# A change to a kernel

A Trainium2 kernel in raw Bass. Each change is traced through the code before it is run; then its result is given, and at the end why.

## The inputs

From the reference program:

~~~python
kernel_name = 'mk_perceiver_d2_seqx_r2_b53e89'
~~~

The reference program's inputs, by name, type and shape:

~~~text
x: float32 [32, 32, 512]
ctx_1024: float32 [32, 257, 512]
L0_attn_w_qkv: float32 [1536, 512]
L0_attn_w_proj: float32 [512, 512]
L0_attn_q_norm_w: float32 [32]
L0_attn_k_norm_w: float32 [32]
L0_ffn_gate_w: float32 [512, 32]
L0_ffn_gate_b: float32 [32]
L0_ffn_w1: float32 [32, 512, 2048]
L0_ffn_b1: float32 [32, 2048]
L0_ffn_w2: float32 [32, 2048, 512]
L0_ffn_b2: float32 [32, 512]
L1_xattn_Wq: float32 [512, 512]
L1_xattn_bq: float32 [512]
L1_xattn_Wk: float32 [512, 512]
L1_xattn_bk: float32 [512]
L1_xattn_Wv: float32 [512, 512]
L1_xattn_bv: float32 [512]
L1_xattn_Wo: float32 [512, 512]
L1_xattn_bo: float32 [512]
L1_attn_norm_g: float32 [512]
L1_attn_norm_b: float32 [512]
L1_attn_qw: float32 [512, 512]
L1_attn_kw: float32 [512, 512]
L1_attn_vw: float32 [512, 512]
L1_attn_ow: float32 [512, 512]
L1_attn_ob: float32 [512]
L1_attn_ffn_norm_g: float32 [512]
L1_attn_ffn_norm_b: float32 [512]
L1_attn_w1: float32 [1024, 512]
L1_attn_b1: float32 [1024]
L1_attn_w2: float32 [512, 1024]
L1_attn_b2: float32 [512]
L1_ffn_w_freq_real: float32 [512, 512]
L1_ffn_w_freq_imag: float32 [512, 512]
L1_ffn_bias: float32 [512]
~~~

## The kernel

This version passes the check below. Parts that the changes do not touch are left out, as marked.

~~~python
import numpy as np
from contextlib import ExitStack
import concourse.bass as bass
from concourse import mybir
B, T, D = 32, 32, 512
S = 257
P = 128
NT = B * T // P
HD = D // 2 + 1
NB = P // T
H, DH = 16, 32
HG, HQ = 4, 4
KD = D // P
SC = 86
SJ = 3
SL = S - 2 * SC
E, F = 32, 2048
CAP = 77
CAPP = 96
FT = F // P
F2 = 2 * D
FT2 = F2 // P
BIGROW = 4096.0
LN_EPS, RMS_EPS, GN_EPS = 1e-5, 1e-6, 1e-5
fp32 = mybir.dt.float32
u32 = mybir.dt.uint32
ALU = mybir.AluOpType
ACT = mybir.ActivationFunctionType
AX = mybir.AxisListType
class Steps:
    def __init__(self, eng, sem):
        self.eng, self.sem, self.base, self.per, self.i, self.k = eng, sem, 0, 0, None, 0
    def loop(self, i, per, first):
        self.base += self.k - first * per
        self.i, self.per, self.k = i, per, 0
    def leave(self, end):
        assert self.k == self.per, f"the loop's turn has {self.k} steps, not {self.per}"
        self.base += end * self.per
        self.i, self.k = None, 0
    def step(self, ins):
        ins.then_inc(self.sem, 1)
        self.k += 1
        at = self.base + self.k
        self.eng.wait_ge(self.sem, at if self.i is None else self.i * self.per + at)
def weave(main, side, after):
    left = list(after)
    for n, _ in enumerate(main):
        while left and left[0] == n:
            left.pop(0)
            next(side, None)
    assert not left, left
    for _ in side:
        raise AssertionError("a piece is left")
def run(stage):
    for _ in stage:
        pass
def interleave(order, **stages):
    for key in order:
        if key in stages:
            next(stages[key], None)
    for key, stage in stages.items():
        for _ in stage:
            raise AssertionError(f"a piece of {key} is left")
def perceiver_kernel(nc, x, ctx, ctxT, wqkv0T, wproj0T, qkw, qkw_sw, cosT, sinS, gate_w, gate_b,
# ... lines 65 to 68 left out
    with ExitStack() as st:
        def sem(name):
            return st.enter_context(nc.semaphore(name))
        WORDS = 53160
        arena = st.enter_context(nc.sbuf_tensor("arena", [P, WORDS], fp32))
        ps = st.enter_context(nc.psum_tensor("ps", [P, 8, 512], fp32))
        uidx = st.enter_context(nc.sbuf_tensor("uidx", [P, 2, 2, NT], u32))
        def view(off, *dims):
            n = int(np.prod(dims))
            assert off + n <= WORDS, (off, dims)
            a = arena[:, off:off + n]
            if len(dims) == 2:
                a = a.rearrange("p (a b) -> p a b", a=dims[0])
            if len(dims) == 3:
                a = a.rearrange("p (a b c) -> p a b c", a=dims[0], b=dims[1])
            if len(dims) == 4:
                a = a.rearrange("p (a b c d) -> p a b c d", a=dims[0], b=dims[1], c=dims[2])
            return a
        class Region:
            def __init__(self, off, size):
                self.at, self.end = off, off + size
            def take(self, *dims):
                n = int(np.prod(dims))
                assert self.at + n <= self.end, (dims, self.at + n - self.end)
                self.at += n
                return view(self.at - n, *dims)
# ... lines 95 to 98 left out
        id_sb, tri_sb, ones_sb, gones_sb = (keep.take(P) for _ in range(4))
# ... lines 100 to 108 left out
        RW = KD * F
        ring_off = [[keep.at + (2 * a + b) * RW for b in range(2)] for a in range(2)]
        w1_sb = [view(ring_off[s][0], KD, F) for s in range(2)]
        w2_sb = [view(ring_off[s][1], FT, D) for s in range(2)]
        work_off = keep.at + 4 * RW
        work_size = WORDS - work_off
        rA = Region(ring_off[1][0], RW)
        wqkv0_sb, wproj0_sb = rA.take(KD, 3 * D), rA.take(KD, D)
        rA = Region(ring_off[1][1], RW)
        ctx_sb = rA.take(NB, SJ, D)
        rA.take(2 * DH)
        CW, SW = rA.take(2, DH), rA.take(2, DH)
        cos_sb, sin_sb, qkw_sb, qkws_sb = rA.take(DH), rA.take(DH), rA.take(2, DH), rA.take(2, DH)
        W = Region(work_off, work_size)
        ctxT_sb = W.take(NB, KD, S)
        zeros = W.take(4, D)
        rA = Region(ring_off[0][0], 2 * RW)
        g_sb, hA, hTA = rA.take(S), rA.take(S), rA.take(SJ, P)
        qkn, ropeA, ropeB, qkr, sq = (rA.take(2 * H, DH) for _ in range(5))
        ms, rs = rA.take(2 * H), rA.take(2 * H)
        xn0, xnT0, xn1 = rA.take(D), rA.take(KD, P), rA.take(D)
        qT = rA.take(HG, P)
        Kbd = rA.take(NB, HG, P)
        vA = rA.take(D)
        sA, pA, pT = rA.take(H, T), rA.take(H, T), rA.take(H, T)
        mxA, sumA, rsA = rA.take(H), rA.take(H), rA.take(H)
        PTb = rA.take(H, P)
        oTA = rA.take(KD, P)
        rM = Region(ring_off[1][1], RW)
        Wr_sb, Wi_sb = rM.take(KD, D), rM.take(KD, D)
        C_sb, S_sb = rM.take(KD, HD), rM.take(KD, HD)
        rM = Region(ring_off[1][0], RW)
        ATr, ATi, tmpM = rM.take(KD, D), rM.take(KD, D), rM.take(2, HD)
        W = Region(work_off, work_size)
        prob, t_a, t_b, oh1, oh2, cnt = (W.take(NT, E) for _ in range(6))
        off_sb = W.take(NT, E)
        pm1, pm2, rv1, rv2, rv3 = (W.take(NT) for _ in range(5))
        kk, pos, val, gidx, sidx = (W.take(2, NT) for _ in range(5))
        W = Region(work_off, work_size)
        hT = [W.take(FT, CAP) for _ in range(2)]
        xeT = [W.take(KD, CAPP) for _ in range(2)]
        y_sb = [W.take(D) for _ in range(2)]
        b2_sb = [W.take(D) for _ in range(2)]
        xe_sb = [W.take(D) for _ in range(2)]
        yg = view(ring_off[1][0], 2 * NT, D)
        rC = Region(ring_off[0][0], RW)
        WkT_sb, WvT_sb, WqT_sb, WoT_sb = (rC.take(KD, D) for _ in range(4))
        rC = Region(ring_off[0][1], RW)
        wqkv1_sb, ow_sb = rC.take(KD, 3 * D), rC.take(KD, D)
        rC = Region(ring_off[1][0], RW)
        fw1_sb, fw2_sb = rC.take(KD, F2), rC.take(FT2, D)
        W = Region(work_off, work_size)
        ctxT_c = W.take(2, KD, SC * SJ)
        PTd = W.take(H, P)
        Qbd1 = PTd.rearrange("p (b g) t -> p b g t", b=NB)
        bv_sb, bo_sb, ob_sb, fb2_sb, fbias_sb = (W.take(D) for _ in range(5))
        decay_sb = W.take(H, T)
        gng_sb, gnb_sb, fng_sb, fnb_sb = (W.take(KD) for _ in range(4))
        fb1_sb = W.take(FT2)
        gs, gvar = W.take(2 * H), W.take(H)
        gm, g2, grs = (W.take(H) for _ in range(3))
        ssq, nrm = W.take(2), W.take(2)
        rC = Region(ring_off[1][1], RW)
        Qbd = rC.take(NB, HG, P)
        v_c, P_c, PT_c, kT_c = rC.take(SJ, D), rC.take(HG, S), rC.take(SJ, HG * P), rC.take(KD, S)
        mxc, nmx, smc, rsc = (rC.take(HG) for _ in range(4))
        oTc = rC.take(D)
        rC = Region(NT * D, NT * D)
        r1, t1, x2 = (rC.take(D) for _ in range(3))
        qTs = t1.rearrange("p (k t) -> p k t", k=KD)
        qk1 = rC.take(2, D)
        hT2 = qk1.rearrange("p a (f t) -> p (a f) t", t=P)
        kT1, v1 = rC.take(KD, P), rC.take(D)
        oT1 = v1
        consts_in, x_in, dft_in, wA_in, wC_in, b1_in = (sem(n) for n in (
            "consts_in", "x_in", "dft_in", "wA_in", "wC_in", "b1_in"))
        x0_in, id_in = sem("x0_in"), sem("id_in")
        pads_zero, zeros_set, xe_zeroed, half_set = (sem(n) for n in ("pads_zero", "zeros_set", "xe_zeroed", "half_set"))
        dve_step, act_step = sem("dve_step"), sem("act_step")
        at_ps, at_tmp, at_sb, m_ps, m_tmp, m_sb = (sem(n) for n in (
# ... lines 189 to 200 left out
        w1_in, w2_in, b2_in, xe_in, y_stored = ([sem(f"{n}{s}") for s in range(2)] for n in (
            "w1_in", "w2_in", "b2_in", "xe_in", "y_stored"))
        xeT_ps, xeT_rdy, h_ps, hb_rdy, hT_rdy, y_ps, y_rdy = (sem(n) for n in (
            "xeT_ps", "xeT_rdy", "h_ps", "hb_rdy", "hT_rdy", "y_ps", "y_rdy"))
        gathered, gathered0, moe_added, wK_in, wF_in = (sem(n) for n in ("gathered", "gathered0", "moe_added", "wK_in", "wF_in"))
        ctxc_in = [sem(f"ctxc_in{s}") for s in range(2)]
        q_ps, Qbd_rdy, k_ps, k_ev, sc_ps, nmx_rdy, exp_c, pn_rdy, v_ps, v_ev, pt_ps, pt_ev, pv_ps, oT_c = (
            sem(n) for n in ("q_ps", "Qbd_rdy", "k_ps", "k_ev", "sc_ps", "nmx_rdy", "exp_c", "pn_rdy",
                             "v_ps", "v_ev", "pt_ps", "pt_ev", "pv_ps", "oT_c"))
        wo_ps, gs_rdy, gst_ps, gv_rdy, grs_rdy = (sem(n) for n in (
            "wo_ps", "gs_rdy", "gst_ps", "gv_rdy", "grs_rdy"))
        qkv1_ps, ssq_rdy, ssc_rdy, nrm_rdy, v1_rdy, q1_rdy, k1_rdy, qkT1_ps, qkT1_rdy, st_ps, PTd_rdy = (
            sem(n) for n in ("qkv1_ps", "ssq_rdy", "ssc_rdy", "nrm_rdy", "v1_rdy", "q1_rdy", "k1_rdy",
                             "qkT1_ps", "qkT1_rdy", "st_ps", "PTd_rdy"))
        oT1_ps, oT1_rdy, ow_ps, f1_ps, f1_rdy, f2_ps, spec_ps, out_rdy, stored = (sem(n) for n in (
            "oT1_ps", "oT1_rdy", "ow_ps", "f1_ps", "f1_rdy", "f2_ps", "spec_ps", "out_rdy", "stored"))
        SCALE = DH ** -0.5
        N_CONST = 7
        WA, WK, WC, WF = 6, 3, 16, 2
        q4 = [slice(32 * q, 32 * q + 32) for q in range(4)]
        HB = 4
        NHB = FT // HB
        PLAN_A = "agzawwgagzgagzaa"
        PLAN_C = [0, 2, 4, 5, 8, 10, 11, 13, 15, 17, 19, 20, 21, 23, 25, 26, 27, 29]
        N_TAIL = 15
        def bS(g): return g
        def bV(j): return (4, 0, 1)[j]
        def bT(j): return (2, 3, 4)[j]
        def bK(m): return m
        bPV = 4
        def rows(ap):
            return ap.rearrange("(k p) n -> p k n", p=P)
        def wait(eng, s, value):
            if not (isinstance(value, int) and value <= 0):
                eng.wait_ge(s, value)
        def first_at(eng, i, tile, s, value):
            if isinstance(i, int) and i == tile:
                eng.wait_ge(s, value)
        def chain(*stages):
            for stage in stages:
                yield from stage
        def phase_a(eng, gated, scored, attended, routed, spectral, my, per):
            run(gated(0))
# ... lines 244 to 253 left out
            run(routed(NT - 1))
        def phase_c(eng, head, cross, tail, my, per, keys0=None):
            run(head(0))
            if keys0 is not None:
                keys0()
            weave(cross(0, True), head(1), PLAN_C[N_TAIL:])
            with eng.Fori(1, NT - 1) as i:
                if my is not None:
                    my.loop(i, per, 1)
                weave(cross(i, True), chain(tail(i - 1), head(i + 1)), PLAN_C)
            if my is not None:
                my.leave(NT - 1)
            weave(cross(NT - 1, False), tail(NT - 2), PLAN_C[:N_TAIL])
            run(tail(NT - 1))
        block = st.enter_context(nc.Block())
        @block.sync
        def _(sp):
            sp.dma_start(x_sb[:, 0, :], x[0:P, :]).then_inc(x0_in, 16)
            sp.dma_start(id_sb, ident).then_inc(id_in, 16)
            def load_ctxT(i):
                for b in range(NB):
                    sp.dma_start(ctxT_sb[:, b, :, 0:S],
                                 ctxT[NB * i + b].rearrange("k p s -> p k s")).then_inc(ctxT_in, 16)
            def load_ctx(i):
                for b in range(NB):
                    sp.dma_start(ctx_sb[0:SC, b, 0:2, :],
                                 ctx[NB * i + b, 0:2 * SC, :].rearrange("(j p) d -> p j d", p=SC)
                                 ).then_inc(ctx_in, 16)
                    sp.dma_start(ctx_sb[0:SL, b, 2, :], ctx[NB * i + b, 2 * SC:S, :]).then_inc(ctx_in, 16)
            load_ctxT(0)
            load_ctx(0)
# ... lines 285 to 294 left out
            for e in range(0, E, 4):
                sp.dma_start(xe_dram[e * CAP:(e + 4) * CAP, :].rearrange("(e c) d -> c e d", c=CAP),
                             zeros[0:CAP, :, :]).then_inc(xe_zeroed, 16)
            with sp.Fori(1, NT) as i:
                sp.wait_ge(x1_ps, i)
# ... lines 300 to 305 left out
            def load_expert(e, s, i):
                def after(sm, value):
                    wait(sp, sm, value)
                after(h_ps, NHB * (e - 1))
                sp.dma_start(w1_sb[s], rows(w1[e])).then_inc(w1_in[s], 16)
                after(y_ps, e - 1)
                sp.dma_start(w2_sb[s], rows(w2[e])).then_inc(w2_in[s], 16)
            def load_rows(e, s):
                wait(sp, xeT_ps, e - 1)
                sp.dma_start(xe_sb[s][0:CAP, :], xe_dram[bass.ts(e, CAP), :]).then_inc(xe_in[s], 16)
                wait(sp, y_rdy, e - 1)
                sp.dma_start(b2_sb[s][0:CAP, :],
                             b2[bass.ts(e, 1), :].rearrange("a d -> (a d)").partition_broadcast(CAP)
                             ).then_inc(b2_in[s], 16)
            sp.wait_ge(gate_ps, NT)
# ... lines 321 to 324 left out
            sp.wait_ge(m_sb, 2 * KD)
            load_expert(1, 1, 0)
            with sp.Fori(1, E // 2) as i:
                for s in range(2):
                    load_expert(2 * i + s, s, i)
                    load_rows(2 * i + s, s)
            def load_c(sm, *pairs):
                for dst, src in pairs:
                    sp.dma_start(dst, src).then_inc(sm, 16)
            sp.wait_ge(h_ps, NHB * (E - 1))
            load_c(wK_in, (WkT_sb, rows(WkT)), (bk_sb, bk), (bq_sb, bq))
            load_c(wC_in, (WvT_sb, rows(WvT)), (WqT_sb, rows(WqT)), (WoT_sb, rows(WoT)))
            sp.wait_ge(y_ps, E - 1)
            load_c(wC_in, (wqkv1_sb, rows(wqkv1T)), (ow_sb, rows(owT)))
            def load_ctxc(bb, s):
                sp.dma_start(ctxT_c[:, s, :, 0:S], ctxT[bb].rearrange("k p s -> p k s")).then_inc(ctxc_in[s], 16)
            load_ctxc(0, 0)
            for s in range(2):
                sp.wait_ge(y_stored[s], 16 * (E // 2))
            load_ctxc(1, 1)
            load_c(wC_in, (bv_sb, bv.partition_broadcast(P)), (bo_sb, bo.partition_broadcast(P)),
                   (gng_sb, gng), (gnb_sb, gnb), (decay_sb, decay), (ob_sb, ob.partition_broadcast(P)),
                   (fng_sb, fng), (fnb_sb, fnb), (fb1_sb, fb1), (fb2_sb, fb2.partition_broadcast(P)),
                   (fbias_sb, fbias.partition_broadcast(P)))
            sp.wait_ge(moe_added, 2 * NT)
            load_c(wF_in, (fw1_sb, rows(fw1T)), (fw2_sb, rows(fw2T)))
            def tile_c(i, more):
                for b in range(2, NB):
                    sp.wait_ge(v_ps, SJ * (NB * i + (b - 1)))
                    load_ctxc(NB * i + b, b % 2)
                if more:
                    for b in range(2):
                        sp.wait_ge(v_ps, SJ * (NB * i + (b + 3)))
                        load_ctxc(NB * i + (NB + b), b)
            def store(i):
                sp.wait_ge(out_rdy, i + 1)
                sp.dma_start(out[bass.ts(i, P), :], x_sb[:, bass.ds(i, 1), :].rearrange("p a d -> p (a d)")
                             ).then_inc(stored, 16)
            tile_c(0, True)
            with sp.Fori(1, NT - 1) as i:
                tile_c(i, True)
                store(i - 1)
            tile_c(NT - 1, False)
            store(NT - 2)
            store(NT - 1)
            sp.wait_ge(stored, 16 * NT)
        @block.gpsimd
        def _(pool):
# ... lines 373 to 375 left out
            def root(src, dst, ready, value, done):
                pool.wait_ge(ready, value)
                pool.tensor_tensor(dst, src, half_sb[:, 0:src.shape[-1]], ALU.pow).then_inc(done, 1)
            def norm_root(a, n):
                root(veps, rstd, ln_stats[a], n + 1, ln_rstd[a])
            def gated(i):
                norm_root(0, i)
                yield
                yield
                yield
                yield
                norm_root(1, i)
                yield
            def scored(i):
                yield
                yield
                root(ms, rs, ms_rdy, i + 1, rs_rdy)
                yield
                yield
                yield
                yield
            def attended(i):
                yield
                yield
                norm_root(2, i)
                yield
            def routed(i):
                yield
                yield
# ... lines 405 to 413 left out
            def store_y(e, s):
                pool.wait_ge(y_rdy, e + 1)
                pool.dma_start(y_dram[bass.ts(e, CAP), :], y_sb[s][0:CAP, :]).then_inc(y_stored[s], 16)
            with pool.Fori(0, E // 2) as i:
                for s in range(2):
# ... lines 419 to 421 left out
            for i in range(NT):
                for k in range(2):
                    pool.indirect_dma_start(
                        out=yg[:, 2 * i + k, :], out_offset=None, in_=y_dram,
                        in_offset=bass.IndirectOffsetOnAxis(ap=uidx[:, 1, k, i:i + 1], axis=0)
                    ).then_inc(gathered if i else gathered0, 16)
            def head(i):
                norm_root(0, NT + i)
                yield
                yield
                yield
            def cross(i, more):
                for _ in range(8 * NB):
                    yield
            def tail(i):
                norm_root(1, 2 * i + NT)
                yield
# ... lines 439 to 455 left out
        def _(act):
# ... lines 457 to 470 left out
            def spectral_chunk(m):
                for half in range(2):
                    n = 2 * m + half
                    act.wait_ge(at_ps, n + 1)
                    if n >= 2:
                        act.wait_ge(at_sb, 2 * (n - 1))
                    act.activation(tmpM[:, half, :], ps[:, 2 * half + 1, 0:HD], ACT.Copy).then_inc(at_tmp, 1)
            def spectral():
                spectral_chunk(0)
                yield
                spectral_chunk(1)
                yield
            def gated(i):
# ... lines 484 to 490 left out
                act.activation(hTA[0:SC, 0:2, :], ps[0:SC, 0, 0:2 * P].rearrange("p (j t) -> p j t", j=2), ACT.Copy
                               ).then_inc(hTA_rdy, 1)
                act.activation(hTA[0:SL, 2, :], ps[0:SL, 0, 2 * P:3 * P], ACT.Copy).then_inc(hTA_rdy, 1)
                yield
                yield
# ... lines 496 to 516 left out
            def attended(i):
                act.wait_ge(sA_rdy, i + 1)
                act.activation(pA, sA, ACT.Exp).then_inc(pA_rdy, 1)
                yield
                act.wait_ge(oTA_ps, i + 1)
                act.activation(oTA, ps[:, 7, :].rearrange("p (k t) -> p k t", k=KD), ACT.Copy).then_inc(oTA_rdy, 1)
                yield
                yield
            def routed(i):
                xT_out(2, i, 7)
                yield
                yield
            act.wait_ge(bd_zero, 1)
            phase_a(act, gated, scored, attended, routed, spectral(), None, None)
            act.wait_ge(pr_sub, 1)
            act.activation(prob, t_a, ACT.Exp).then_inc(pr_exp, 1)
            spectral_chunk(2)
            spectral_chunk(3)
# ... lines 535 to 543 left out
            def rows_out(e, s):
                act.wait_ge(xeT_ps, e + 1)
                act.activation(xeT[s][:, :, 0:CAP], ps[:, 6 + s, 0:KD * CAP].rearrange("p (k c) -> p k c", k=KD),
                               ACT.Copy).then_inc(xeT_rdy, 1)
            def hidden_out(e, s):
                for g in range(NHB):
                    act.wait_ge(hb_rdy, NHB * e + (g + 1))
                    hg = hT[s][:, g * HB:(g + 1) * HB, :]
                    act.activation(hg, hg, ACT.Gelu).then_inc(hT_rdy, 1)
            rows_out(0, 0)
# ... lines 554 to 559 left out
            hidden_out(E - 1, 1)
            def head(i):
                yield
                xT_out(0, NT + i, 5)
                yield
                yield
            def keys_out(bb):
                for m in range(KD):
                    act.wait_ge(k_ps, KD * bb + (m + 1))
                    act.activation(kT_c[:, m, :], ps[:, bK(m), 0:S], ACT.Identity,
                                   bias=bk_sb[:, m:m + 1], scale=1.0).then_inc(k_ev, 1)
                    if m == 1:
                        yield
            def cross(i, more):
                for b in range(NB):
                    bb = NB * i + b
                    for g in range(HG):
                        act.wait_ge(nmx_rdy, HG * bb + (g + 1))
                        act.activation(P_c[:, g, :], ps[:, bS(g), 0:S], ACT.Exp, bias=nmx[:, g:g + 1],
                                       scale=SCALE, accum_out=smc[:, g:g + 1]).then_inc(exp_c, 1)
                    yield
                    yield
                    yield
                    yield
                    for j in range(SJ):
                        r = SC if j < 2 else SL
                        act.wait_ge(pt_ps, SJ * bb + (j + 1))
                        act.activation(PT_c[0:r, j, :], ps[0:r, bT(j), :], ACT.Copy).then_inc(pt_ev, 1)
                    yield
                    if b < NB - 1 or more:
                        yield from keys_out(bb + 1)
                    else:
                        yield
                    yield
                    yield
            def tail(i):
                yield
                yield
                xT_out(1, 3 * i + NT, 5, gng_sb, gnb_sb)
                yield
                act.wait_ge(qkv1_ps, i + 1)
# ... lines 601 to 610 left out
                for q in range(HQ):
                    act.activation(Qbd1[q4[q], :, :, q4[q]],
                                   ps[q4[q], 6, :].rearrange("p (g b t) -> p b g t", g=HG, b=NB), ACT.Copy
                                   ).then_inc(qkT1_rdy, 1)
                yield
# ... lines 616 to 625 left out
                for f in range(FT2):
                    ins = act.activation(hT2[:, f, :], ps[:, 5 + f // 4, (f % 4) * P:(f % 4 + 1) * P],
                                         ACT.Silu, bias=fb1_sb[:, f:f + 1], scale=1.0)
                    if f == FT2 - 1:
                        ins.then_inc(f1_rdy, 1)
# ... lines 631 to 643 left out
        def _(dve):
            my = Steps(dve, dve_step)
            TT, TS, STT = dve.tensor_tensor, dve.tensor_scalar, dve.scalar_tensor_tensor
            def bc(ap, *shape):
                return ap.broadcast_to(list(shape))
            def layer_norm(a, src, dst, n, done=None):
                dve.drain()
                dve.bn_stats(stats, src)
                dve.drain()
                my.step(dve.bn_aggr(mv, stats))
                TS(veps, mv[:, 1:2], LN_EPS, None, ALU.add).then_inc(ln_stats[a], 1)
                dve.wait_ge(ln_rstd[a], n + 1)
                ins = TS(dst, src, mv[:, 0:1], rstd, ALU.subtract, ALU.mult)
                if done is None:
                    my.step(ins)
                else:
                    ins.then_inc(done, 1)
            my.step(dve.memset(PTb, 0.0))
            dve.memset(Kbd, 0.0).then_inc(bd_zero, 1)
            def tile_of(a, i):
                if isinstance(i, int):
                    return a[:, i, :]
                return a[:, bass.ds(i, 1), :].rearrange("p a d -> p (a d)")
# ... lines 667 to 680 left out
            def scored(i):
# ... lines 682 to 689 left out
                my.step(dve.reduce_sum(ms, sq, AX.X))
                TS(ms, ms, 1.0 / DH, RMS_EPS, ALU.mult, ALU.add).then_inc(ms_rdy, 1)
                yield
                dve.wait_ge(rs_rdy, i + 1)
# ... lines 694 to 729 left out
            def routed(i):
                yield
                dve.wait_ge(gate_ps, i + 1)
                TT(tile_of(lg, i), ps[:, 7, 0:E], gb_sb, ALU.add).then_inc(lg_rdy, 1)
                yield
            def mirrored(dst, plain, other, done):
                scale = 1.0 if done is at_sb else 1.0 / D
                STT(dst[:, 0:HD], plain[:, 0:HD], scale, other[:, 0:HD], ALU.mult, ALU.add).then_inc(done, 1)
                STT(dst[:, HD:D], plain[:, HD - 2:0:-1], scale, other[:, HD - 2:0:-1],
                    ALU.mult, ALU.subtract).then_inc(done, 1)
            def spectral_chunk(m):
                dve.wait_ge(at_tmp, 2 * m + 1)
                mirrored(ATr[:, m, :], ps[:, 0, :], tmpM[:, 0, :], at_sb)
                dve.wait_ge(at_tmp, 2 * m + 2)
                STT(ATi[:, m, 0:HD], tmpM[:, 1, :], -1.0, ps[:, 2, 0:HD], ALU.mult, ALU.add).then_inc(at_sb, 1)
                STT(ATi[:, m, HD:D], tmpM[:, 1, HD - 2:0:-1], -1.0, ps[:, 2, HD - 2:0:-1],
                    ALU.mult, ALU.subtract).then_inc(at_sb, 1)
            def spectral():
                spectral_chunk(0)
                yield
                spectral_chunk(1)
                yield
# ... lines 752 to 755 left out
            def over_e(v):
                return bc(v.unsqueeze(2), P, NT, E)
# ... lines 758 to 806 left out
            def expert(e, s, i):
                for g in range(NHB):
                    dve.wait_ge(h_ps, NHB * e + (g + 1))
                    fs = slice(g * HB, (g + 1) * HB)
                    TT(hT[s][:, fs, :], ps[:, g, 0:HB * CAPP].rearrange("p (f c) -> p f c", c=CAPP)[:, :, 0:CAP],
                       bc(tile_of(b1_sb, e)[:, fs].unsqueeze(2), P, HB, CAP), ALU.add).then_inc(hb_rdy, 1)
                dve.wait_ge(b2_in[s], 16 * i + 16)
                dve.wait_ge(y_ps, e + 1)
                wait(dve, y_stored[s], 16 * i)
                TT(y_sb[s][0:CAP, :], ps[0:CAP, 4 + s, :], b2_sb[s][0:CAP, :], ALU.add).then_inc(y_rdy, 1)
            for s in range(2):
                expert(s, s, 0)
# ... lines 819 to 826 left out
            def add_experts(i):
                for k in range(2):
                    ins = STT(x_sb[:, i, :], yg[:, 2 * i + k, :], wts[:, k, i:i + 1], x_sb[:, i, :],
                              ALU.mult, ALU.add)
                    ins.then_inc(moe_added, 1)
                    dve.wait_ge(moe_added, 2 * i + k + 1)
            dve.wait_ge(gathered0, 32)
            add_experts(0)
            def group_sums(src):
                step(TT(t1, src, src, ALU.mult))
                step(dve.reduce_sum(gs[:, 0:H], src.rearrange("p (g c) -> p g c", g=H), AX.X))
                dve.reduce_sum(gs[:, H:2 * H], t1.rearrange("p (g c) -> p g c", g=H), AX.X).then_inc(gs_rdy, 1)
            def group_norm(src, n, bank):
                dve.wait_ge(gst_ps, n + 1)
                step(dve.tensor_copy(gm, ps[:, bank, 0:H]))
                step(TT(g2, gm, gm, ALU.mult))
                step(TT(gvar, ps[:, bank, H:2 * H], g2, ALU.subtract))
                TS(gvar, gvar, 0.0, GN_EPS, ALU.max, ALU.add).then_inc(gv_rdy, 1)
                step(TT(t1.rearrange("p (g c) -> p g c", g=H), src.rearrange("p (g c) -> p g c", g=H),
                        bc(gm.unsqueeze(2), P, H, DH), ALU.subtract))
                dve.wait_ge(grs_rdy, n + 1)
                TT(xn.rearrange("p (g c) -> p g c", g=H), t1.rearrange("p (g c) -> p g c", g=H),
                   bc(grs.unsqueeze(2), P, H, DH), ALU.mult).then_inc(xn_rdy[1], 1)
            def head(i):
                layer_norm(0, tile_of(x_sb, i), xn, NT + i, xn_rdy[0])
                yield
                yield
                dve.wait_ge(q_ps, i + 1)
                step(TT(qTs, ps[:, 7, :].rearrange("p (k t) -> p k t", k=KD), bc(bq_sb.unsqueeze(2), P, KD, P), ALU.add))
                for q in range(HQ):
                    dve.tensor_copy(Qbd[q4[q], :, :, q4[q]],
                                    qTs[q4[q]].rearrange("p g (b t) -> p b g t", b=NB)).then_inc(Qbd_rdy, 1)
                yield
            def cross(i, more):
                for b in range(NB):
                    bb = NB * i + b
                    for g in range(HG):
                        dve.wait_ge(sc_ps, HG * bb + (g + 1))
                        step(dve.reduce_max(mxc[:, g:g + 1], ps[:, bS(g), 0:S], AX.X))
                        TS(nmx[:, g:g + 1], mxc[:, g:g + 1], -SCALE, None, ALU.mult).then_inc(nmx_rdy, 1)
                    yield
                    dve.wait_ge(exp_c, HG * bb + HG)
                    step(dve.reciprocal(rsc, smc))
                    for g in range(HG):
                        TS(P_c[:, g, :], P_c[:, g, :], rsc[:, g:g + 1], None, ALU.mult).then_inc(pn_rdy, 1)
                    for j in range(SJ):
                        r = SC if j < 2 else SL
                        dve.wait_ge(v_ps, SJ * bb + (j + 1))
                        TT(v_c[0:r, j, :], ps[0:r, bV(j), :], bv_sb[0:r, :], ALU.add).then_inc(v_ev, 1)
                        yield
                    yield
                    yield
                    yield
                    dve.wait_ge(pv_ps, bb + 1)
                    pv = ps[:, bPV, :].rearrange("p (g t) -> p g t", g=HG)
                    o3 = oTc.rearrange("p (g t) -> p g t", g=HG)
                    for q in range(HQ):
                        dve.tensor_copy(o3[q4[q], :, q4[b]], pv[q4[q], :, q4[q]]).then_inc(oT_c, 1)
                    yield
            def decayed(i):
                dve.wait_ge(st_ps, i + 1)
                for b in range(NB):
                    STT(PTd[q4[b], :, q4[b]], ps[q4[b], 5, :].rearrange("p (h t) -> p h t", h=H), SCALE,
                        decay_sb[q4[b]], ALU.mult, ALU.mult).then_inc(PTd_rdy, 1)
            def tail(i):
                xt = tile_of(x_sb, i)
                dve.wait_ge(wo_ps, i + 1)
# ... lines 894 to 901 left out
                dve.wait_ge(ssq_rdy, 2 * i + 2)
                TS(ssq, ssq, 1e-24, None, ALU.max).then_inc(ssc_rdy, 1)
                dve.wait_ge(nrm_rdy, i + 1)
                TS(qk1[:, 1, :], ps[:, 7, :], nrm[:, 1:2], None, ALU.mult).then_inc(k1_rdy, 1)
                yield
                yield
# ... lines 908 to 922 left out
                step(TT(t1, t1, x2, ALU.add))
                TT(xt, xt, t1, ALU.add)
                layer_norm(1, xt, xn, 2 * i + (NT + 1), xn_rdy[1])
                yield
                yield
                dve.wait_ge(spec_ps, i + 1)
                step(TT(t1, ps[:, 6, :], fbias_sb, ALU.add))
                TT(xt, xt, t1, ALU.add).then_inc(out_rdy, 1)
                yield
            def other_tiles():
                dve.wait_ge(gathered, 32 * (NT - 1))
                for i in range(1, NT):
                    add_experts(i)
                dve.wait_ge(wC_in, 16 * WC)
            dve.wait_ge(wK_in, 16 * WK)
            phase_c(dve, head, cross, tail, my, 43, other_tiles)
        @block.tensor
        def _(pe):
            def group(dst, pairs, last=None):
                for n, (lhsT, rhs) in enumerate(pairs):
                    ins = pe.matmul(dst, lhsT, rhs, start=(n == 0), stop=(n == len(pairs) - 1))
                if last is not None:
                    ins.then_inc(last, 1)
            def chunk(k):
                return slice(k * P, (k + 1) * P)
            def transposes(a, src, n, bank):
                pe.wait_ge(xn_rdy[a], n + 1)
                for k in range(KD):
                    ins = pe.transpose(ps[:, bank, chunk(k)], src[:, chunk(k)], id_sb)
                ins.then_inc(xT_ps[a], 1)
            def product(bank, pairs, last=None):
                group(ps[:, bank, 0:HD], [(a[:, k, cs], f[:, k, :]) for a, cs, f in pairs for k in range(KD)], last)
            def spectral_chunk(m):
                for half, (f0, f1) in enumerate(((C_sb, S_sb), (S_sb, C_sb))):
                    n = 2 * m + half
                    if n >= 2:
                        pe.wait_ge(at_sb, 2 * (n - 1))
                    product(2 * half, [(Wr_sb, chunk(m), f0)])
                    product(2 * half + 1, [(Wi_sb, chunk(m), f1)], at_ps)
            def spectral():
                pe.wait_ge(dft_in, 16 * 4)
                spectral_chunk(0)
                yield
                spectral_chunk(1)
                yield
# ... lines 968 to 1038 left out
            def routed(i):
                first_at(pe, i, 0, consts_in, 16 * N_CONST)
                transposes(2, xn, i, 7)
                yield
                pe.wait_ge(xT_rdy[2], i + 1)
                group(ps[:, 7, 0:E], [(xnT[:, k, :], gw_sb[:, k, :]) for k in range(KD)], gate_ps)
                yield
# ... lines 1046 to 1059 left out
            def rows_in(e, s, i):
                pe.wait_ge(xe_in[s], 16 * i + 16)
                for k in range(KD):
                    ins = pe.transpose(ps[:, 6 + s, k * CAP:(k + 1) * CAP], xe_sb[s][0:CAP, chunk(k)],
                                       id_sb[0:CAP, 0:CAP])
                ins.then_inc(xeT_ps, 1)
            def hidden(e, s, i):
                pe.wait_ge(xeT_rdy, e + 1)
                pe.wait_ge(w1_in[s], 16 * i + 16)
                for f in range(FT):
                    g, c = f // HB, f % HB
                    group(ps[:, g, c * CAPP:(c + 1) * CAPP],
                          [(w1_sb[s][:, k, chunk(f)], xeT[s][:, k, :]) for k in range(KD)],
                          h_ps if c == HB - 1 else None)
            def result(e, s, i):
                pe.wait_ge(w2_in[s], 16 * i + 16)
                wait(pe, y_rdy, e - 1)
                for f in range(FT):
                    if f % HB == 0:
                        pe.wait_ge(hT_rdy, NHB * e + (f // HB + 1))
                    ins = pe.matmul(ps[0:CAP, 4 + s, :], hT[s][:, f, :], w2_sb[s][:, f, :],
                                    start=(f == 0), stop=(f == FT - 1))
                ins.then_inc(y_ps, 1)
            def pair(i, last=False):
                for s in range(2):
                    hidden(2 * i + s, s, i)
                    if s == 0:
                        rows_in(2 * i + 1, 1, i)
                    elif not last:
                        rows_in(2 * i + 2, 0, i + 1)
                    result(2 * i + s, s, i)
            rows_in(0, 0, 0)
            pair(0)
            with pe.Fori(1, E // 2 - 1) as i:
                pair(i)
            pair(E // 2 - 1, True)
            def head(i):
                yield
                transposes(0, xn, NT + i, 5)
                yield
                pe.wait_ge(xT_rdy[0], NT + i + 1)
                for m in range(KD):
                    group(ps[:, 7, chunk(m)], [(WqT_sb[:, k, chunk(m)], xnT[:, k, :]) for k in range(KD)],
                          q_ps if m == KD - 1 else None)
                yield
            def keys(i, b, before):
                bb = NB * i + b
                pe.wait_ge(ctxc_in[b % 2], 32 * i + 16 * (b // 2 + 1))
                for m in range(KD):
                    if before is not None:
                        pe.wait_ge((v_ev, v_ev, pt_ev, pt_ev)[m], SJ * before + (2, 3, 1, 2)[m])
                    group(ps[:, bK(m), 0:S],
                          [(WkT_sb[:, k, chunk(m)], ctxT_c[:, b % 2, k, 0:S]) for k in range(KD)], k_ps)
                    if m == 1:
                        yield
            def cross(i, more):
                pe.wait_ge(Qbd_rdy, HQ * i + HQ)
                for b in range(NB):
                    bb = NB * i + b
                    s = b % 2
                    for g in range(HG):
                        pe.wait_ge(k_ev, KD * bb + (g + 1))
                        pe.matmul(ps[:, bS(g), 0:S], Qbd[:, b, g, :], kT_c[:, g, :],
                                  start=True, stop=True).then_inc(sc_ps, 1)
                    yield
                    for j in range(SJ):
                        r = SC if j < 2 else SL
                        if j == 0:
                            wait(pe, oT_c, HQ * bb)
                        else:
                            pe.wait_ge(exp_c, HG * bb + j)
                        group(ps[0:r, bV(j), :],
                              [(ctxT_c[:, s, k, j * SC:j * SC + r], WvT_sb[:, k, :]) for k in range(KD)], v_ps)
                        yield
                    pe.wait_ge(pn_rdy, HG * bb + HG)
                    for j in range(SJ):
                        r = SC if j < 2 else SL
                        if j == 2:
                            pe.wait_ge(v_ev, SJ * bb + 1)
                        for g in range(HG):
                            ins = pe.transpose(ps[0:r, bT(j), chunk(g)], P_c[:, g, j * SC:j * SC + r], id_sb)
                        ins.then_inc(pt_ps, 1)
                    yield
                    if b < NB - 1:
                        yield from keys(i, b + 1, bb)
                    elif more:
                        yield from keys(i + 1, 0, bb)
                    else:
                        yield
                    yield
                    pe.wait_ge(pt_ev, SJ * bb + SJ)
                    pe.wait_ge(v_ev, SJ * bb + SJ)
                    for g in range(HG):
                        group(ps[:, bPV, chunk(g)],
                              [(v_c[0:r, j, chunk(g)], PT_c[0:r, j, chunk(g)]) for j, r in enumerate((SC, SC, SL))],
                              pv_ps if g == HG - 1 else None)
                    yield
            def group_sums(n, bank):
                pe.wait_ge(gs_rdy, n + 1)
                pe.matmul(ps[:, bank, 0:2 * H], gones_sb, gs, start=True, stop=True).then_inc(gst_ps, 1)
            def tail(i):
                pe.wait_ge(oT_c, NB * HQ * i + NB * HQ)
                group(ps[:, 6, :], [(oTc[:, chunk(k)], WoT_sb[:, k, :]) for k in range(KD)], wo_ps)
                yield
                group_sums(2 * i, 7)
                yield
                transposes(1, xn, 3 * i + NT, 5)
                yield
                pe.wait_ge(xT_rdy[1], 3 * i + (NT + 1))
                for a in range(3):
                    group(ps[:, (6, 7, 5)[a], :],
                          [(xnT[:, k, :], wqkv1_sb[:, k, a * D:(a + 1) * D]) for k in range(KD)],
                          qkv1_ps if a == 2 else None)
                yield
                pe.wait_ge(q1_rdy, i + 1)
                pe.wait_ge(k1_rdy, i + 1)
                for a in range(2):
                    for k in range(KD):
                        ins = pe.transpose(ps[:, 6 + a, chunk(k)], qk1[:, a, chunk(k)], id_sb)
                ins.then_inc(qkT1_ps, 1)
                yield
                pe.wait_ge(qkT1_rdy, 5 * i + 5)
                for g in range(HG):
                    for b in range(NB):
                        ins = pe.matmul(ps[q4[b], 5, chunk(g)], kT1[:, g, q4[b]], Qbd1[:, b, g, :],
                                        start=True, stop=True)
                ins.then_inc(st_ps, 1)
                yield
                yield
                pe.wait_ge(PTd_rdy, NB * i + NB)
                for g in range(HG):
                    for q in range(HQ):
                        h = HQ * g + q
                        ins = pe.matmul(ps[q4[q], 7, chunk(g)], v1[:, h * DH:(h + 1) * DH], PTd[:, h, :],
                                        start=True, stop=True)
                ins.then_inc(oT1_ps, 1)
# ... lines 1196 to 1222 left out
def constants():
# ... lines 1224 to 1234 left out
    c["causal"] = np.tile(np.where(t[None, :] <= t[:, None], 0.0, -1e30).astype(np.float32), (NB, 1))
    c["iotad"] = np.tile((E - np.arange(E)).astype(np.float32), (P, 1))
# ... lines 1237 to 1239 left out
    c["cosT"] = np.tile(np.concatenate([cos, cos], 1), (NB, 1))
    c["sinS"] = np.tile(np.concatenate([-sin, sin], 1), (NB, 1))
# ... lines 1242 to 1246 left out
    c["decay"] = np.tile(dec, (NB, 1, 1))
    return c
def columns(v):
    return v.reshape(-1, P).T
def kernel(**inputs):
# ... lines 1252 to 1278 left out
    for name, v in laid.items():
        v = np.ascontiguousarray(v)
        arrays[f"in_{name}"] = v
        aps[name] = nc.dram_tensor(f"in_{name}", v.shape, mybir.dt.from_np(v.dtype), kind="ExternalInput").ap()
    aps["out"] = nc.dram_tensor("out_0", (B * T, D), fp32, kind="ExternalOutput").ap()
    aps["xe_dram"] = nc.dram_tensor("xe_rows", (E * CAP, D), fp32).ap()
    aps["y_dram"] = nc.dram_tensor("y_rows", (E * CAP, D), fp32).ap()
# ... lines 1286 to 1289 left out
~~~

## The check

Each version is built for the chip and then run in the instruction-level simulator with its race detector on. The run must end, and the outputs must be finite and agree with the reference within bounds. A version can fail by a data race, a semaphore race, a deadlock, NaN or inf, wrong values, a read of memory that it has not written, or a refusal by the build. The simulator fills memory that was never written with NaN and refuses most reads of bytes that still belong to an earlier tile.

## Change 1, to the kernel above

~~~diff
--- before.py
+++ after.py
@@ -158,7 +158,7 @@
         rC = Region(ring_off[1][0], RW)
         fw1_sb, fw2_sb = rC.take(KD, F2), rC.take(FT2, D)
         W = Region(work_off, work_size)
-        ctxT_c = W.take(2, KD, SC * SJ)
+        ctxT_c = W.take(KD, 2 * S)
         PTd = W.take(H, P)
         Qbd1 = PTd.rearrange("p (b g) t -> p b g t", b=NB)
         bv_sb, bo_sb, ob_sb, fb2_sb, fbias_sb = (W.take(D) for _ in range(5))
@@ -170,7 +170,7 @@
         ssq, nrm = W.take(2), W.take(2)
         rC = Region(ring_off[1][1], RW)
         Qbd = rC.take(NB, HG, P)
-        v_c, P_c, PT_c, kT_c = rC.take(SJ, D), rC.take(HG, S), rC.take(SJ, HG * P), rC.take(KD, S)
+        v_c, P_c, PT_c, kT_c = rC.take(SJ, D), rC.take(HG, S + 1), rC.take(SJ, HG * P), rC.take(KD, S)
         mxc, nmx, smc, rsc = (rC.take(HG) for _ in range(4))
         oTc = rC.take(D)
         rC = Region(NT * D, NT * D)
@@ -223,8 +223,14 @@
         PLAN_A = "agzawwgagzgagzaa"
         PLAN_C = [0, 2, 4, 5, 8, 10, 11, 13, 15, 17, 19, 20, 21, 23, 25, 26, 27, 29]
         N_TAIL = 15
+        NV = 5
+        def v_chunks(s): return ((0, 1, 2), (3, 4))[s]
+        def v_rows(c): return min(P, 2 * S - P * c)
+        def v_before(i, b): return 2 * NV * i + (NV * (b // 2) + 3 * (b % 2))
+        def v_after(i, b): return 2 * NV * i + (0, 3, 5, 8, 10)[b + 1]
+        def key_rows(s): return (P, P, 1 + s)
         def bS(g): return g
-        def bV(j): return (4, 0, 1)[j]
+        def bV(n): return (4, 0, 1)[n]
         def bT(j): return (2, 3, 4)[j]
         def bK(m): return m
         bPV = 4
@@ -337,7 +343,7 @@
             sp.wait_ge(y_ps, E - 1)
             load_c(wC_in, (wqkv1_sb, rows(wqkv1T)), (ow_sb, rows(owT)))
             def load_ctxc(bb, s):
-                sp.dma_start(ctxT_c[:, s, :, 0:S], ctxT[bb].rearrange("k p s -> p k s")).then_inc(ctxc_in[s], 16)
+                sp.dma_start(ctxT_c[:, :, s * S:(s + 1) * S], ctxT[bb].rearrange("k p s -> p k s")).then_inc(ctxc_in[s], 16)
             load_ctxc(0, 0)
             for s in range(2):
                 sp.wait_ge(y_stored[s], 16 * (E // 2))
@@ -350,11 +356,11 @@
             load_c(wF_in, (fw1_sb, rows(fw1T)), (fw2_sb, rows(fw2T)))
             def tile_c(i, more):
                 for b in range(2, NB):
-                    sp.wait_ge(v_ps, SJ * (NB * i + (b - 1)))
+                    sp.wait_ge(v_ps, v_after(i, b - 2))
                     load_ctxc(NB * i + b, b % 2)
                 if more:
                     for b in range(2):
-                        sp.wait_ge(v_ps, SJ * (NB * i + (b + 3)))
+                        sp.wait_ge(v_ps, v_after(i, b + 2))
                         load_ctxc(NB * i + (NB + b), b)
             def store(i):
                 sp.wait_ge(out_rdy, i + 1)
@@ -575,14 +581,13 @@
                     bb = NB * i + b
                     for g in range(HG):
                         act.wait_ge(nmx_rdy, HG * bb + (g + 1))
-                        act.activation(P_c[:, g, :], ps[:, bS(g), 0:S], ACT.Exp, bias=nmx[:, g:g + 1],
+                        act.activation(P_c[:, g, b % 2:b % 2 + S], ps[:, bS(g), 0:S], ACT.Exp, bias=nmx[:, g:g + 1],
                                        scale=SCALE, accum_out=smc[:, g:g + 1]).then_inc(exp_c, 1)
                     yield
                     yield
                     yield
                     yield
-                    for j in range(SJ):
-                        r = SC if j < 2 else SL
+                    for j, r in enumerate(key_rows(b % 2)):
                         act.wait_ge(pt_ps, SJ * bb + (j + 1))
                         act.activation(PT_c[0:r, j, :], ps[0:r, bT(j), :], ACT.Copy).then_inc(pt_ev, 1)
                     yield
@@ -860,19 +865,25 @@
             def cross(i, more):
                 for b in range(NB):
                     bb = NB * i + b
+                    s = b % 2
                     for g in range(HG):
                         dve.wait_ge(sc_ps, HG * bb + (g + 1))
                         step(dve.reduce_max(mxc[:, g:g + 1], ps[:, bS(g), 0:S], AX.X))
                         TS(nmx[:, g:g + 1], mxc[:, g:g + 1], -SCALE, None, ALU.mult).then_inc(nmx_rdy, 1)
+                    if s == 1:
+                        step(dve.memset(P_c[:, :, 0:1], 0.0))
                     yield
                     dve.wait_ge(exp_c, HG * bb + HG)
                     step(dve.reciprocal(rsc, smc))
                     for g in range(HG):
-                        TS(P_c[:, g, :], P_c[:, g, :], rsc[:, g:g + 1], None, ALU.mult).then_inc(pn_rdy, 1)
-                    for j in range(SJ):
-                        r = SC if j < 2 else SL
-                        dve.wait_ge(v_ps, SJ * bb + (j + 1))
-                        TT(v_c[0:r, j, :], ps[0:r, bV(j), :], bv_sb[0:r, :], ALU.add).then_inc(v_ev, 1)
+                        TS(P_c[:, g, s:s + S], P_c[:, g, s:s + S], rsc[:, g:g + 1], None, ALU.mult
+                           ).then_inc(pn_rdy, 1)
+                    for n, c in enumerate(v_chunks(s)):
+                        r = v_rows(c)
+                        dve.wait_ge(v_ps, v_before(i, b) + (n + 1))
+                        TT(v_c[0:r, c % 3, :], ps[0:r, bV(n), :], bv_sb[0:r, :], ALU.add).then_inc(v_ev, 1)
+                        yield
+                    if s == 1:
                         yield
                     yield
                     yield
@@ -935,7 +946,7 @@
                     add_experts(i)
                 dve.wait_ge(wC_in, 16 * WC)
             dve.wait_ge(wK_in, 16 * WK)
-            phase_c(dve, head, cross, tail, my, 43, other_tiles)
+            phase_c(dve, head, cross, tail, my, 45, other_tiles)
         @block.tensor
         def _(pe):
             def group(dst, pairs, last=None):
@@ -1103,13 +1114,17 @@
                           q_ps if m == KD - 1 else None)
                 yield
             def keys(i, b, before):
-                bb = NB * i + b
                 pe.wait_ge(ctxc_in[b % 2], 32 * i + 16 * (b // 2 + 1))
                 for m in range(KD):
                     if before is not None:
-                        pe.wait_ge((v_ev, v_ev, pt_ev, pt_ev)[m], SJ * before + (2, 3, 1, 2)[m])
+                        ib, bp = before
+                        if m < 2:
+                            pe.wait_ge(v_ev, v_before(ib, bp) + (2 if m == 0 else len(v_chunks(bp % 2))))
+                        else:
+                            pe.wait_ge(pt_ev, SJ * (NB * ib + bp) + (m - 1))
                     group(ps[:, bK(m), 0:S],
-                          [(WkT_sb[:, k, chunk(m)], ctxT_c[:, b % 2, k, 0:S]) for k in range(KD)], k_ps)
+                          [(WkT_sb[:, k, chunk(m)], ctxT_c[:, k, (b % 2) * S:(b % 2 + 1) * S]) for k in range(KD)],
+                          k_ps)
                     if m == 1:
                         yield
             def cross(i, more):
@@ -1122,37 +1137,40 @@
                         pe.matmul(ps[:, bS(g), 0:S], Qbd[:, b, g, :], kT_c[:, g, :],
                                   start=True, stop=True).then_inc(sc_ps, 1)
                     yield
-                    for j in range(SJ):
-                        r = SC if j < 2 else SL
-                        if j == 0:
+                    for n, c in enumerate(v_chunks(s)):
+                        r = v_rows(c)
+                        if n == 0:
                             wait(pe, oT_c, HQ * bb)
                         else:
-                            pe.wait_ge(exp_c, HG * bb + j)
-                        group(ps[0:r, bV(j), :],
-                              [(ctxT_c[:, s, k, j * SC:j * SC + r], WvT_sb[:, k, :]) for k in range(KD)], v_ps)
+                            pe.wait_ge(exp_c, HG * bb + n)
+                        if c == 2:
+                            pe.wait_ge(ctxc_in[1], 32 * i + 16 * (b // 2 + 1))
+                        group(ps[0:r, bV(n), :],
+                              [(ctxT_c[:, k, c * P:c * P + r], WvT_sb[:, k, :]) for k in range(KD)], v_ps)
+                        yield
+                    if s == 1:
                         yield
                     pe.wait_ge(pn_rdy, HG * bb + HG)
-                    for j in range(SJ):
-                        r = SC if j < 2 else SL
+                    for j, r in enumerate(key_rows(s)):
                         if j == 2:
-                            pe.wait_ge(v_ev, SJ * bb + 1)
+                            pe.wait_ge(v_ev, v_before(i, b) + 1)
                         for g in range(HG):
-                            ins = pe.transpose(ps[0:r, bT(j), chunk(g)], P_c[:, g, j * SC:j * SC + r], id_sb)
+                            ins = pe.transpose(ps[0:r, bT(j), chunk(g)], P_c[:, g, j * P:j * P + r], id_sb)
                         ins.then_inc(pt_ps, 1)
                     yield
                     if b < NB - 1:
-                        yield from keys(i, b + 1, bb)
+                        yield from keys(i, b + 1, (i, b))
                     elif more:
-                        yield from keys(i + 1, 0, bb)
+                        yield from keys(i + 1, 0, (i, b))
                     else:
                         yield
                     yield
                     pe.wait_ge(pt_ev, SJ * bb + SJ)
-                    pe.wait_ge(v_ev, SJ * bb + SJ)
+                    pe.wait_ge(v_ev, v_before(i, b) + len(v_chunks(s)))
                     for g in range(HG):
                         group(ps[:, bPV, chunk(g)],
-                              [(v_c[0:r, j, chunk(g)], PT_c[0:r, j, chunk(g)]) for j, r in enumerate((SC, SC, SL))],
-                              pv_ps if g == HG - 1 else None)
+                              [(v_c[0:r, (2 * s + j) % 3, chunk(g)], PT_c[0:r, j, chunk(g)])
+                               for j, r in enumerate(key_rows(s))], pv_ps if g == HG - 1 else None)
                     yield
             def group_sums(n, bank):
                 pe.wait_ge(gs_rdy, n + 1)
~~~

### Trace

1. The hunks, in order.
- `ctxT_c` goes from `W.take(2, KD, SC * SJ)` (2064 words) to `W.take(KD, 2 * S)` (2056 words). Both slots now interleave per k, and later takes of that `W` move down 8 words.
- `P_c` rows widen from 257 to 258.
- Helpers `v_chunks`, `v_rows`, `v_before`, `v_after`, `key_rows` are new; `bV` only renames its argument.
- `load_ctxc` writes `ctxT_c[:, :, s * S:(s + 1) * S]`; `tile_c` waits `v_ps` by `v_after`.
- ScalarE: exp lands at column offset `b % 2`; PT copies use `key_rows`.
- VectorE: a memset of `P_c[:, :, 0:1]` for odd b, shifted normalisation, 3 or 2 V chunks in `v_c[c % 3]`, 45 steps per turn.
- TensorE: `keys` takes a pair `before`; V groups go over 128 packed keys with a wait on `ctxc_in[1]`; transposes and PV use the new rows.

2. Packing arithmetic. 2S = 514 columns. Chunks 0 to 3 have 128 rows and chunk 4 has `min(128, 514 - 512)` = 2. Even b owns columns 0..256: chunks 0, 1 and row 0 of chunk 2, rows (128, 128, 1). Odd b owns 257..513. With a zero in column 0 of `P_c`, columns 0..257 meet global keys 256..513, rows (128, 128, 2). Slots `(2 * s + j) % 3` are 0,1,2 for even b and 2,0,1 for odd b, matching `c % 3`. The values agree.

3. V counts. `v_before(i, b)` gives 10i + 0, 3, 5, 8 and `v_after(i, b)` for b = 0..3 gives 10i + 3, 5, 8, 10. Each even b increments `v_ps` and `v_ev` three times and each odd b twice, ten per tile. First tile: 0, 3, 5, 8; tile 3: 30, 33, 35, 38; last tile 7: 70, 73, 75, 78. Consistent.

4. Does chunk 2 read the odd batch before it lands? The line `pe.wait_ge(ctxc_in[1], 32 * i + 16 * (b // 2 + 1))` gives 32i+16 at b=0 and 32i+32 at b=2. Slot 1 gets two loads per tile, so these are exactly the loads for b=1 and b=3. The b=3 load waits `v_after(i, 1)` = 10i+5, reached without b=2, so no cycle forms. The next load into a slot follows the V groups that read it: chunk 2 is in the 3 counted before slot 0 is reloaded, and chunks 3 and 4 are in the 5 counted before slot 1 is.

5. PSUM banks. V uses banks 4, 0, 1, or 4, 0 for odd b. Bank 4 waits `oT_c`; banks 0 and 1 wait `exp_c` 4bb+1 and 4bb+2. Next keys at m=0 wait the second V eviction; at m=1 they wait the third, or for odd b the second again. Bank 1 then held scores whose exp is finished, since `pn_rdy` at 4bb+4 follows VectorE's wait on `exp_c`. Transpose j=2 into bank 4 waits `v_before + 1`. Ordered.

6. The added memset. Its VectorE neighbours are the last `nmx` write and the wait on `exp_c`. Earlier transposes of column 0 finished before `pv_ps`, for which VectorE waited at the end of the previous b. Exp for odd b writes columns 1..257, disjoint from it. `step` waits for completion, and `pn_rdy` follows in program order, so the transposes see the zero. Two extra steps per tile make 43 + 2 = 45. VectorE yields per b remain 1 + 3 + 3 + 1 = 8, odd b getting the extra yield.

7. `v_c` reuse: odd b overwrites slots 0 and 1 after VectorE waited for the even batch's `pv_ps`; slot 2, all 128 rows, stays for odd b. The even batch after that overwrites slot 2 only after the odd `pv_ps`. Closed.

8. Space: the `ring_off[1][1]` region takes Qbd 2048 + v_c 1536 + P_c 1032 + PT_c 1536 + kT_c 1028 + 16 + 512 = 7708 of 8192 words. It fits.

9. What shares memory with `ctxT_c`? `W = Region(work_off, work_size)` restarts for both the expert stage and this one. There `hT = [W.take(FT, CAP) for _ in range(2)]` takes 16 * 77 = 1232 words each: `hT[0]` at 0..1231, `hT[1]` at 1232..2463. Before the change slot 0 of `ctxT_c` was words 0..1031, inside `hT[0]` alone. After it, slot 0 is words 514k..514k+256: 0..256, 514..770, 1028..1284, 1542..1798. Words 1232..1284 and 1542..1798 lie in `hT[1]`.

10. Is `hT[1]` dead when slot 0 is loaded? `sp.wait_ge(y_ps, E - 1)` waits for 31, then `load_ctxc(0, 0)` is issued, before the waits on `y_stored`. `ins.then_inc(y_ps, 1)` reaches 31 when `result(30)` completes. In `pair(E // 2 - 1, True)` the order is hidden(30), rows_in(31), result(30), hidden(31), result(31). So expert 31, with s = 1, is still ahead: VectorE's TT writes `hT[1]`, ScalarE's Gelu reads and rewrites it, and `result(31)` reads `hT[s][:, f, :]`.

11. Could something hold the load longer? Between the wait and the load stands only `load_c(wC_in, (wqkv1_sb, ...), (ow_sb, ...))`, two DMA issues without waits. Of the two `ctxT_c` slot loads, the `y_stored` waits guard `load_ctxc(1, 1)` only. No later increment from expert 31 precedes the DMA, so its writes are unordered with all three engines' accesses to `hT[1]`. The Trainium skill's DMA page makes the completion semaphore the ordering a kernel author has; none links these accesses.

12. Weighing. Packing, counts, banks and the memset hold. The fault is the first `ctxT_c` load, which the interleaved layout spreads into `hT[1]` while expert 31 is live. It is met at the end of the expert stage, before any cross attention, and lack of ordering holds on every schedule. Possible bad values would come later. The forecast is a data race on SBUF.

Verdict before the run: it fails with a data race (chance of passing: 4 in 100).

### Result

The version failed with a data race.

~~~text
RaceCondition: Single-core race (core 0)
WRITE(arena) without proper synchronization with prior op WRITE(arena) that updates ctxc_in0 to 16, but this WRITE only waited on ctxc_in0 >= 0. The prior op is SDMA packets on HWDGE queue of SP (qSPDynamicHW) engines 0,1,2,3,4,5,6,7,8,9,10,11,12,13,14,15 (#261 on engine 0).
Prior Instruction I-238 :  SP DMACopy out=[dt.float32@arena_set+45602:[[53160, 128], [514, 4], [1, 257]]] in=[dt.float32@in_ctxT_set:[[257, 128], [32896, 4], [1, 257]]] queue=qSPDynamicHW mode=Copy oob_is_err=True cce_op=AluOpType.bypass single_packet=False ant_dge_precooked=True  update:S[ctxc_in0]+=16
Current Instruction I-1931 : DVE TensorTensor out=[dt.float32@arena_set+46834:[[53160, 128], [1, 308]]] in=[dt.float32@ps_set:[[4096, 128], [96, 4], [1, 77]], dt.float32@arena_set:R[DVE_tmp_1938][[53160, 128], [1, 4], [0, 77]]] op=AluOpType.add  update:S[hb_rdy]++1
~~~

## Trying a fix

Steps 9 and 10 found this fault. Prior I-238 is the slot-0 load at 45602, step 514; current I-1931 is VectorE's 308-word `hT[1]` write at 46834, offset 1232. A repair must order that load after expert 31; the existing `y_stored` waits do.

~~~diff
--- before.py
+++ after.py
@@ -345,7 +345,7 @@
             def load_ctxc(bb, s):
                 sp.dma_start(ctxT_c[:, :, s * S:(s + 1) * S], ctxT[bb].rearrange("k p s -> p k s")).then_inc(ctxc_in[s], 16)
-            load_ctxc(0, 0)
             for s in range(2):
                 sp.wait_ge(y_stored[s], 16 * (E // 2))
+            load_ctxc(0, 0)
             load_ctxc(1, 1)
             load_c(wC_in, (bv_sb, bv.partition_broadcast(P)), (bo_sb, bo.partition_broadcast(P)),
~~~

`y_stored[1]` at 256 follows the last `y_rdy`, hence `y_ps` at 32 and every access to `hT[1]`. Both packed slots are then loaded into dead words. No expert work waits for `ctxc_in[0]`, so the move adds no cycle, and no count changes. The remaining risk is a fault hidden in the cross-attention stage: the 45 steps, the shifted 8 words of `PTd` and later takes, or the one-row transposes. The recounted values hold, so a pass is likely. Chance of passing: 88 in 100.

The patched version passed the check.

The pass confirms that the moved load no longer races with `hT[1]`; the patched version was not run on a chip. The patch cures the fault with more order than needed: `y_ps` at `E` already follows the last read of `hT[1]`. It also holds the slot-0 load until the last stores from `y_sb` are done, though that load does not touch `y_sb`. That `store_y` runs once for each expert rests on lines 419 to 421, which are left out. "A repair must order that load after expert 31" is too strong: placing `hT[1]` beyond the 2056 words would also separate them, if no buffer that is still live at the load is moved into the words that it leaves.

## Why change 1 failed

The rule comes from the code: a load into reused words must be ordered after the last access to those words through every earlier buffer that it touches. In the kernel before the change, slot 0 was one block inside `hT[0]`, whose last reader is `result(30)`, so `y_ps` at 31 was enough. Slot 1 had the `y_stored` waits.

The fault could give wrong values on a chip too: nothing orders the load against expert 31, so it could overwrite hidden values that `result(31)` has still to read, or expert 31's writes to `hT[1]` could overwrite the context.

The trace in hindsight. Steps 9 to 11 decided it, and they hold. Recounted: 10 V groups per tile, 45 steps, 7708 of 8192 words. The packing and counts of steps 2 to 7 remain in the patched version, which leaves their lines alone, so its simulator pass supports them for the simulator.

To carry over. When the layout of a buffer that reuses an earlier stage's region changes, as here from separate slots to interleaved ones, recompute each slot's words and check every earlier buffer they now touch against the waits before that slot's first load.
